# First version of a fused transformer block: banded 16-head attention, then a top-6 mixture of experts, as five hand-synchronised engine programs looping over four sequences

A Trainium2 kernel in raw Bass, reviewed for correctness before it was run.

## The reference

~~~python
import numpy as np
import jax
import jax.numpy as jnp
def _softmax(x, axis=-1):
    return jax.nn.softmax(x, axis=axis)
def _gelu(x):
    return jax.nn.gelu(x, approximate=True)
def _silu(x):
    return jax.nn.silu(x)
def _sigmoid(x):
    return jax.nn.sigmoid(x)
def _layernorm(x, axis=-1, eps=1e-05):
    m = jnp.mean(x, axis=axis, keepdims=True)
    v = jnp.var(x, axis=axis, keepdims=True)
    return (x - m) / jnp.sqrt(v + eps)
def _scatter_add(tgt, idx, src, axis=0):
    return tgt.at[idx].add(src)
def _segment_sum(src, seg, n):
    return jax.ops.segment_sum(src, seg, n)
kernel_name = 'mk_sandwich_d1_jaxref_r8_5a9215'
def setup_inputs(seed: int=0):
    np.random.seed(seed)
    _w = jnp.asarray
    def _L0_attn_setup():
        import jax, jax.numpy as jnp
        import numpy as np
        NUM_HEADS = 16
        WINDOW_SIZE = 32
        key = jax.random.key(seed)
        ks = jax.random.split(key, 5)
        B, S, H = (2, 256, 128)
        scale = 0.02
        return {'x': jax.random.normal(ks[0], (B, S, H), dtype=jnp.float32), 'Wq': jax.random.normal(ks[1], (H, H), dtype=jnp.float32) * scale, 'bq': jnp.zeros((H,), dtype=jnp.float32), 'Wk': jax.random.normal(ks[2], (H, H), dtype=jnp.float32) * scale, 'bk': jnp.zeros((H,), dtype=jnp.float32), 'Wv': jax.random.normal(ks[3], (H, H), dtype=jnp.float32) * scale, 'bv': jnp.zeros((H,), dtype=jnp.float32), 'Wo': jax.random.normal(ks[4], (H, H), dtype=jnp.float32) * scale, 'bo': jnp.zeros((H,), dtype=jnp.float32)}
    _L0_attn_in = _L0_attn_setup()
    def _L0_ffn_setup():
        import jax, jax.numpy as jnp
        import numpy as np
        B, S, H = (2, 256, 128)
        I = 64
        E_R, E_Z = (32, 8)
        E_T = E_R + E_Z
        K = 6
        SCALE = 2.5
        W_INIT = 0.02
        key = jax.random.key(seed)
        k0, k1, k2, k3 = jax.random.split(key, 4)
        return {'hidden_states': jax.random.normal(k0, (B, S, H), jnp.float32), 'classifier_weight': jax.random.normal(k1, (E_T, H), jnp.float32) * W_INIT, 'e_score_correction_bias': jnp.zeros((E_T,), jnp.float32), 'gate_up_proj': jax.random.normal(k2, (E_T, 2 * I, H), jnp.float32) * W_INIT, 'down_proj': jax.random.normal(k3, (E_R, H, I), jnp.float32) * W_INIT}
    _L0_ffn_in = _L0_ffn_setup()
    _d = {'L0_attn_x': _L0_attn_in['x'], 'L0_attn_Wq': _L0_attn_in['Wq'], 'L0_attn_bq': _L0_attn_in['bq'], 'L0_attn_Wk': _L0_attn_in['Wk'], 'L0_attn_bk': _L0_attn_in['bk'], 'L0_attn_Wv': _L0_attn_in['Wv'], 'L0_attn_bv': _L0_attn_in['bv'], 'L0_attn_Wo': _L0_attn_in['Wo'], 'L0_attn_bo': _L0_attn_in['bo'], 'L0_ffn_classifier_weight': _L0_ffn_in['classifier_weight'], 'L0_ffn_e_score_correction_bias': _L0_ffn_in['e_score_correction_bias'], 'L0_ffn_gate_up_proj': _L0_ffn_in['gate_up_proj'], 'L0_ffn_down_proj': _L0_ffn_in['down_proj']}
    _x0 = _d['L0_attn_x']
    _d['L0_attn_x'] = jax.random.normal(jax.random.fold_in(jax.random.key(seed), 1), (4, 512, 128), dtype=_x0.dtype)
    del _x0
    return _d
def reference(L0_attn_x, L0_attn_Wq, L0_attn_bq, L0_attn_Wk, L0_attn_bk, L0_attn_Wv, L0_attn_bv, L0_attn_Wo, L0_attn_bo, L0_ffn_classifier_weight, L0_ffn_e_score_correction_bias, L0_ffn_gate_up_proj, L0_ffn_down_proj):
    def _L0_attn_ref(x, Wq, bq, Wk, bk, Wv, bv, Wo, bo):
        import jax, jax.numpy as jnp
        import numpy as np
        NUM_HEADS = 16
        WINDOW_SIZE = 32
        B, S, Hs = x.shape
        nh = NUM_HEADS
        hd = Hs // nh
        half_w = WINDOW_SIZE // 2
        q = (x @ Wq + bq).reshape(B, S, nh, hd)
        k = (x @ Wk + bk).reshape(B, S, nh, hd)
        v = (x @ Wv + bv).reshape(B, S, nh, hd)
        scores = jnp.einsum('bqhd,bkhd->bhqk', q, k) / jnp.sqrt(jnp.asarray(hd, x.dtype))
        idx = jnp.arange(S)
        band = jnp.abs(idx[:, None] - idx[None, :]) <= half_w
        scores = jnp.where(band[None, None, :, :], scores, -jnp.inf)
        attn = jax.nn.softmax(scores, axis=-1)
        out = jnp.einsum('bhqk,bkhd->bqhd', attn, v).reshape(B, S, Hs)
        return out @ Wo + bo
    def _L0_ffn_ref(hidden_states, classifier_weight, e_score_correction_bias, gate_up_proj, down_proj):
        import jax, jax.numpy as jnp
        import numpy as np
        B, S, H = (2, 256, 128)
        I = 64
        E_R, E_Z = (32, 8)
        E_T = E_R + E_Z
        K = 6
        SCALE = 2.5
        W_INIT = 0.02
        orig_shape = hidden_states.shape
        x = hidden_states.reshape(-1, H).astype(jnp.float32)
        T = x.shape[0]
        logits = x @ classifier_weight.T
        scores = jax.nn.softmax(logits, axis=-1)
        _, topk_idx = jax.lax.top_k(scores + e_score_correction_bias[None, :], K)
        topk_w = jnp.take_along_axis(scores, topk_idx, axis=1) * SCALE
        w_full = jnp.zeros((T, E_T), jnp.float32).at[jnp.arange(T)[:, None], topk_idx].add(topk_w)
        zero_w = w_full[:, E_R:].sum(axis=-1, keepdims=True)
        out0 = x * zero_w
        routed_w = w_full[:, :E_R].T
        def body(out, xs):
            Wgu, Wd, we = xs
            gate, up = jnp.split(x @ Wgu.T, 2, axis=-1)
            y = jax.nn.silu(gate) * up @ Wd.T
            return (out + we[:, None] * y, None)
        out, _ = jax.lax.scan(body, out0, (gate_up_proj[:E_R], down_proj, routed_w))
        return out.reshape(orig_shape).astype(hidden_states.dtype)
    x = L0_attn_x
    x = x + _layernorm(_L0_attn_ref(_layernorm(x, axis=-1), L0_attn_Wq, L0_attn_bq, L0_attn_Wk, L0_attn_bk, L0_attn_Wv, L0_attn_bv, L0_attn_Wo, L0_attn_bo), axis=-1)
    x = x + _layernorm(_L0_ffn_ref(_layernorm(x, axis=-1), L0_ffn_classifier_weight, L0_ffn_e_score_correction_bias, L0_ffn_gate_up_proj, L0_ffn_down_proj), axis=-1)
    return x
_drawn_inputs = setup_inputs
def setup_inputs(seed=0):
    import zlib
    import numpy as np
    out = dict(_drawn_inputs(seed))
    spreads = {'L0_attn_bq': (0.0, 0.8),
     'L0_attn_bk': (0.0, 0.8),
     'L0_attn_bv': (0.0, 0.1),
     'L0_attn_bo': (0.0, 0.1),
     'L0_ffn_e_score_correction_bias': (0.0, 0.1)}
    factors = {'L0_attn_Wq': 8.0,
     'L0_attn_Wk': 8.0,
     'L0_ffn_classifier_weight': 8.0,
     'L0_ffn_gate_up_proj': 8.0,
     'L0_ffn_down_proj': 8.0}
    for name, (base, spread) in spreads.items():
        noise = np.random.default_rng([zlib.crc32(name.encode()), seed]).standard_normal(out[name].shape)
        drawn = base * np.exp(spread * noise) if base else spread * noise
        out[name] = jnp.asarray(drawn.astype(out[name].dtype))
    for name, factor in factors.items():
        out[name] = (out[name] * factor).astype(out[name].dtype)
    return out
~~~

## The kernel

A first version; none has passed the check yet.

The kernel runs the whole block on one core, with one sequence of 512 tokens per loop trip. Attention packs four heads per 32-partition group, scores 32-query blocks against 64 keys, adds the band mask through an identity matmul and gets the softmax denominators from extra mask columns beside V. The router stays in fp32 and picks six experts with max and match_replace. Experts run in pairs, with float32r operands split into high and low parts so that three products approach fp32 accuracy, and the engines are tied together by counting semaphores.

~~~python
from contextlib import ExitStack
import numpy as np
import concourse.bass as bass
from concourse import mybir
from concourse.alu_op_type import AluOpType as ALU
ACT = mybir.ActivationFunctionType
F32 = mybir.dt.float32
F32R = mybir.dt.float32r
BF16 = mybir.dt.bfloat16
AX_X = mybir.AxisListType.X
P = 128
HEADS, HD = 16, 8
HG = 4
HPG = HEADS // HG
HALF_W = 16
QB = 32
KW = QB + 2 * HALF_W
NEG = -1e30
EPS = 1e-5
EXPERTS, ROUTED, TOPK = 40, 32, 6
PAIRS = ROUTED // 2
INNER = 64
ROUTE_SCALE = 2.5
TAKEN, SENTINEL = 3e38, -3e38
def shape_constants(S):
    nb = S // QB
    ident = np.eye(P, dtype=np.float32)
    p = np.arange(P)
    qmask = ((p[:, None] // HD) % HPG == np.arange(HPG)).astype(np.float32)
    vmask = (p[:, None] // QB == np.arange(HPG)).astype(np.float32)
    sel = np.zeros((P, PAIRS, P), np.float32)
    for pair in range(PAIRS):
        for m in range(P):
            e = 2 * pair + m // INNER
            sel[[e, ROUTED + e], pair, m] = 1.0
    table = np.concatenate([ident, qmask, vmask], axis=1)
    q = np.arange(P) % QB
    band = np.zeros((P, nb, KW), np.float32)
    for b in range(nb):
        query, key = b * QB + q[:, None], b * QB - HALF_W + np.arange(KW)[None, :]
        seen = (np.abs(query - key) <= HALF_W) & (key >= 0) & (key < S)
        band[:, b] = np.where(seen, 0.0, NEG)
    return table, band.reshape(P, nb * KW), sel[0:2 * ROUTED].reshape(2 * ROUTED, PAIRS * P)
def build_block(nc, x, Wq, bq, Wk, bk, Wv, bv, Wo, bo, cls_w, cls_bias, w_gu, w_down, table, band, selector, out):
    NSEQ, S, _ = x.shape
    TILES = S // P
    NB = S // QB
    NC = NB + 1
    PAD = HALF_W
    GW = HPG * HD + HPG
    HALF = NB // 2
    scale = 1.0 / float(np.sqrt(HD))
    TW = P + 2 * HPG
    with ExitStack() as ctx:
        def sb(name, shape, dt=F32):
            return ctx.enter_context(nc.sbuf_tensor(name, shape, dt))
        def sem(name):
            return ctx.enter_context(nc.semaphore(name))
        def bank(name):
            return ctx.enter_context(nc.psum_tensor(name, [P, 512], F32))
        gate_ps, up_ps, route_ps, y_ps = bank("gate_ps"), bank("up_ps"), bank("route_ps"), bank("y_ps")
        score_ps = ctx.enter_context(nc.psum_tensor("score_ps", [P, 2, 512], F32))
        work_a, work_b = bank("work_a"), bank("work_b")
        table_sb = sb("table_sb", [P, TW])
        ident = table_sb[:, 0:P]
        qmask = table_sb[:, P:P + HPG]
        vmask = table_sb[:, P + HPG:TW]
        ident_bf = sb("ident_bf", [P, P], BF16)
        select = sb("select", [2 * ROUTED, PAIRS * P], F32R)
        band_sb = sb("band_sb", [P, NB * KW])
        band_bf = sb("band_bf", [P, NB * KW], BF16)
        minus_half = sb("minus_half", [P, TILES])
        eps_sb = sb("eps_sb", [P, TILES])
        wq_sb, wk_sb, wv_sb, wo_sb = (sb(n, [P, P]) for n in ("wq_sb", "wk_sb", "wv_sb", "wo_sb"))
        bq_sb, bk_sb, bv_sb = (sb(n, [P, 1]) for n in ("bq_sb", "bk_sb", "bv_sb"))
        bq_masked = sb("bq_masked", [P, HPG])
        bv_wide = sb("bv_wide", [P, P])
        bo_wide = sb("bo_wide", [P, P])
        out_bias = sb("out_bias", [P, P])
        cls_sb = sb("cls_sb", [EXPERTS, P])
        cls_t = sb("cls_t", [P, EXPERTS])
        cls_bias_sb = sb("cls_bias_sb", [P, EXPERTS])
        gu_hi, gu_lo = (sb(n, [P, PAIRS, 2, P], F32R) for n in ("gu_hi", "gu_lo"))
        down_hi, down_lo = (sb(n, [P, PAIRS, P], F32R) for n in ("down_hi", "down_lo"))
        x_all = sb("x_all", [P, NSEQ * TILES, P])
        res_all = sb("res_all", [P, NSEQ * TILES, P])
        stats = sb("stats", [P, TILES, 6])
        moments = sb("moments", [P, TILES, 2])
        var_eps = sb("var_eps", [P, TILES])
        rstd = sb("rstd", [P, TILES])
        xn = sb("xn", [P, TILES, P])
        xn_t = sb("xn_t", [P, S + 2 * PAD])
        q_blocks = sb("q_blocks", [P, NB, HPG, QB])
        k_t = sb("k_t", [P, S + 2 * PAD])
        v_blocks = sb("v_blocks", [P, NC, HG, GW])
        row_max = sb("row_max", [P, 2, HALF])
        shifted = sb("shifted", [P, 2, 2 * HALF * KW])
        probs = sb("probs", [P, 2, 2 * HALF * KW])
        probs_t = sb("probs_t", [P, HG, NB * KW])
        denom_inv = sb("denom_inv", [P, TILES, HG, HPG])
        heads_out = sb("heads_out", [P, TILES, P])
        heads_t = sb("heads_t", [P, S])
        attn = sb("attn", [P, TILES, P])
        attn_n = sb("attn_n", [P, TILES, P])
        x1 = sb("x1", [P, TILES, P])
        x2 = sb("x2", [P, TILES, P])
        x2_t = sb("x2_t", [P, S])
        x2_hi, x2_lo = sb("x2_hi", [P, S], F32R), sb("x2_lo", [P, S], F32R)
        r_max = sb("r_max", [P, TILES])
        r_shift = sb("r_shift", [P, TILES, EXPERTS])
        r_exp = sb("r_exp", [P, TILES, EXPERTS])
        r_sum = sb("r_sum", [P, TILES])
        r_inv = sb("r_inv", [P, TILES])
        r_score = sb("r_score", [P, TILES, EXPERTS])
        r_biased = sb("r_biased", [P, TILES, EXPERTS + 2])
        top8 = sb("top8", [P, TILES, 8])
        r_marked = sb("r_marked", [P, TILES, EXPERTS + 2])
        r_scaled = sb("r_scaled", [P, TILES, EXPERTS])
        r_weight = sb("r_weight", [P, TILES, EXPERTS])
        zero_w = sb("zero_w", [P, TILES])
        route_hl = sb("route_hl", [P, TILES, P], F32R)
        route_t = sb("route_t", [2 * ROUTED, S], F32R)
        silu_sb = sb("silu_sb", [P, 2, S])
        gated = sb("gated", [P, 2, S])
        hidden = sb("hidden", [P, 2, S])
        h_hi, h_lo = sb("h_hi", [P, 3, S], F32R), sb("h_lo", [P, 3, S], F32R)
        y_t = sb("y_t", [P, S])
        ffn = sb("ffn", [P, TILES, P])
        ffn_n = sb("ffn_n", [P, TILES, P])
        gu_rows = probs_t[:].rearrange("p g c -> p (g c)").rearrange("p (a s m) -> p a s m", a=PAIRS, s=2)
        down_rows = probs[:].rearrange("p u c -> p (u c)").rearrange("p (a m) -> p a m", a=PAIRS)
        selector_rows = res_all[0:2 * ROUTED].rearrange("p t h -> p (t h)")
        consts_in, small_in, gu_in, down_in, x_in, out_done = map(sem, (
            "consts_in", "small_in", "gu_in", "down_in", "x_in", "out_done"))
        pool_consts = sem("pool_consts")
        tables_ready = sem("tables_ready")
        turned = sem("turned")
        turned_hi = sem("turned_hi")
        turned_lo = sem("turned_lo")
        setup_pe = sem("setup_pe")
        setup_act = sem("setup_act")
        blocks_zero = sem("blocks_zero")
        pads_set = sem("pads_set")
        dve_step = sem("dve_step")
        pool_step = sem("pool_step")
        moments_ready, rstd_ready = sem("moments_ready"), sem("rstd_ready")
        xn_ready, xn_turned, xn_t_ready = sem("xn_ready"), sem("xn_turned"), sem("xn_t_ready")
        q_done, k_done, q_ready, k_ready = sem("q_done"), sem("k_done"), sem("q_ready"), sem("k_ready")
        v_done, v_ready = sem("v_done"), sem("v_ready")
        scores_done, shifted_ready, probs_ready, probs_t_ready = map(sem, (
            "scores_done", "shifted_ready", "probs_ready", "probs_t_ready"))
        pv_done, heads_ready, heads_turned, heads_t_ready, attn_done = map(sem, (
            "pv_done", "heads_ready", "heads_turned", "heads_t_ready", "attn_done"))
        x2_ready, x2_turned, x2_t_ready, x2_hi_ready, x2_lo_ready = map(sem, (
            "x2_ready", "x2_turned", "x2_t_ready", "x2_hi_ready", "x2_lo_ready"))
        logits_done, r_shift_ready, r_exp_ready, route_ready, route_turned, route_t_ready = map(sem, (
            "logits_done", "r_shift_ready", "r_exp_ready", "route_ready", "route_turned", "route_t_ready"))
        gate_done, up_done, route_wide, silu_ready, gated_ready, hidden_ready = map(sem, (
            "gate_done", "up_done", "route_wide", "silu_ready", "gated_ready", "hidden_ready"))
        h_hi_ready, h_lo_ready, down_done = map(sem, ("h_hi_ready", "h_lo_ready", "down_done"))
        y_t_ready, y_turned, res_ready = map(sem, ("y_t_ready", "y_turned", "res_ready"))
        GU_BANKS, DOWN_BANKS = 2 * PAIRS // 4, PAIRS // 4
        STAGES = [(gp, hf) for gp in range(HG // 2) for hf in range(2)]
        SMALL = 10
        block = ctx.enter_context(nc.Block())
        @block.sync
        def _(sp):
            sp.dma_start(x_all[:], x.rearrange("s (j p) h -> p (s j) h", p=P)).then_inc(x_in, 16)
            sp.dma_start(table_sb[:], table).then_inc(consts_in, 16)
            sp.dma_start(band_sb[:], band).then_inc(consts_in, 16)
            sp.dma_start(selector_rows, selector).then_inc(consts_in, 16)
            for dst, src in ((wq_sb, Wq), (wk_sb, Wk), (wv_sb, Wv), (wo_sb, Wo)):
                sp.dma_start(dst[:], src).then_inc(small_in, 16)
            for dst, src in ((bq_sb, bq), (bk_sb, bk), (bv_sb, bv)):
                sp.dma_start(dst[:], src.rearrange("(p a) -> p a", a=1)).then_inc(small_in, 16)
            sp.dma_start(bo_wide[:], bo.partition_broadcast(P)).then_inc(small_in, 16)
            sp.dma_start(cls_bias_sb[:], cls_bias.partition_broadcast(P)).then_inc(small_in, 16)
            sp.dma_start(cls_sb[:], cls_w).then_inc(small_in, 16)
            gu = w_gu[0:ROUTED].rearrange("(p e) (s i) h -> e i p s h", e=2, s=2)
            for e in range(2):
                for s in range(2):
                    sp.dma_start(gu_rows[INNER * e:INNER * (e + 1), :, s, :], gu[e, :, :, s, :]).then_inc(gu_in, 16)
            sp.dma_start(down_rows.rearrange("h p (e i) -> h (p e) i", e=2),
                         w_down.rearrange("e h i -> h e i")).then_inc(down_in, 16)
            with sp.Fori(0, NSEQ) as s:
                sp.wait_ge(res_ready, s + 1)
                sp.dma_start(out[bass.ds(s, 1)].rearrange("a (j p) h -> p (a j) h", p=P),
                             res_all[:, bass.ds(s * TILES, TILES), :]).then_inc(out_done, 16)
            sp.wait_ge(out_done, 16 * NSEQ)
        @block.gpsimd
        def _(pool):
            pool.memset(minus_half[:], -0.5).then_inc(pool_consts, 1)
            pool.memset(eps_sb[:], EPS).then_inc(pool_consts, 1)
            pool.memset(route_hl[:, :, 2 * ROUTED:].bitcast(F32), 0.0).then_inc(pool_consts, 1)
            pool.memset(r_biased[:], SENTINEL).then_inc(pool_consts, 1)
            pool.memset(v_blocks[:], 0.0).then_inc(blocks_zero, 1)
            for t in (xn_t, k_t):
                pool.memset(t[:, 0:PAD], 0.0).then_inc(pads_set, 1)
                pool.memset(t[:, S + PAD:S + 2 * PAD], 0.0).then_inc(pads_set, 1)
            pool.wait_ge(pool_consts, 4)
            def inverse_deviation(s, k):
                pool.wait_ge(moments_ready, s * 4 + k)
                pool.tensor_tensor(var_eps[:], moments[:, :, 1], eps_sb[:], ALU.add).then_inc(pool_step, 1)
                pool.wait_ge(pool_step, s * 4 + k)
                pool.tensor_tensor(rstd[:], var_eps[:], minus_half[:], ALU.pow).then_inc(rstd_ready, 1)
            def x2_low(s):
                pool.wait_ge(x2_t_ready, s + 1)
                pool.wait_ge(x2_hi_ready, s + 1)
                pool.tensor_tensor(x2_lo[:], x2_t[:], x2_hi[:].bitcast(F32), ALU.subtract).then_inc(x2_lo_ready, 1)
            def hidden_low(s, p):
                n = s * PAIRS + p
                pool.wait_ge(h_hi_ready, n + 1)
                if p >= 3:
                    pool.wait_ge(down_done, n - 2)
                pool.tensor_tensor(h_lo[:, p % 3, :], hidden[:, p % 2, :], h_hi[:, p % 3, :].bitcast(F32),
                                   ALU.subtract).then_inc(h_lo_ready, 1)
            with pool.Fori(0, NSEQ) as s:
                for k in (1, 2, 3):
                    inverse_deviation(s, k)
                x2_low(s)
                for p in range(PAIRS):
                    hidden_low(s, p)
                inverse_deviation(s, 4)
        @block.scalar
        def _(act):
            for n in range(GU_BANKS):
                act.wait_ge(turned, n + 1)
                act.activation(gu_hi[:, 2 * n:2 * n + 2].rearrange("p a s m -> p (a s m)"),
                               (work_a, work_b)[n % 2][:], ACT.Copy).then_inc(turned_hi, 1)
            for n in range(DOWN_BANKS):
                act.wait_ge(turned, GU_BANKS + n + 1)
                act.activation(down_hi[:, 4 * n:4 * n + 4].rearrange("p a m -> p (a m)"),
                               (work_a, work_b)[n % 2][:], ACT.Copy).then_inc(turned_hi, 1)
            act.wait_ge(tables_ready, 1)
            act.wait_ge(small_in, 16 * SMALL)
            act.wait_ge(pads_set, 4)
            def turn_xn(s):
                act.wait_ge(xn_turned, s + 1)
                act.activation(xn_t[:, PAD:PAD + S], work_a[:], ACT.Copy).then_inc(xn_t_ready, 1)
            def queries_keys(s):
                act.wait_ge(q_done, s + 1)
                for h in range(HPG):
                    act.activation(q_blocks[:, :, h, :], work_b[:].rearrange("p (b q) -> p b q", b=NB), ACT.Identity, bias=bq_masked[:, h:h + 1],
                                   scale=qmask[:, h:h + 1]).then_inc(q_ready, 1)
                act.wait_ge(k_done, s + 1)
                act.activation(k_t[:, PAD:PAD + S], work_a[:], ACT.Identity, bias=bk_sb[:, 0:1]).then_inc(k_ready, 1)
            def values(s):
                act.wait_ge(v_done, s + 1)
                for h in range(HPG):
                    keys = slice(QB * h, QB * (h + 1))
                    act.activation(v_blocks[keys, :, :, HD * h:HD * (h + 1)],
                                   score_ps[keys].rearrange("p a c -> p (a c)")[:, 0:NC * HG * HD].rearrange(
                                       "p (c g d) -> p c g d", c=NC, g=HG), ACT.Copy).then_inc(v_ready, 1)
            def exponentials(s, u):
                n = s * len(STAGES) + u
                act.wait_ge(shifted_ready, n + 1)
                if u >= 2:
                    act.wait_ge(probs_t_ready, n - 1)
                act.activation(probs[:, u % 2, :], shifted[:, u % 2, :], ACT.Exp, scale=scale).then_inc(probs_ready, 1)
            def turn_heads(s):
                act.wait_ge(heads_turned, s + 1)
                act.activation(heads_t[:], score_ps[:, 0, :], ACT.Copy).then_inc(heads_t_ready, 1)
            def turn_x2(s):
                act.wait_ge(x2_turned, s + 1)
                act.activation(x2_hi[:], work_a[:], ACT.Copy).then_inc(x2_hi_ready, 1)
                act.activation(x2_t[:], work_a[:], ACT.Copy).then_inc(x2_t_ready, 1)
            def route_exp(s):
                act.wait_ge(r_shift_ready, s + 1)
                act.activation(r_exp[:], r_shift[:], ACT.Exp).then_inc(r_exp_ready, 1)
            def turn_route(s):
                act.wait_ge(route_turned, s + 1)
                act.activation(route_t[:], work_a[0:2 * ROUTED, :], ACT.Copy).then_inc(route_t_ready, 1)
            def silu(s, p):
                n = s * PAIRS + p
                act.wait_ge(gate_done, n + 1)
                if p >= 2:
                    act.wait_ge(gated_ready, n - 1)
                act.activation(silu_sb[:, p % 2, :], gate_ps[:], ACT.Silu).then_inc(silu_ready, 1)
            def hidden_high(s, p):
                n = s * PAIRS + p
                act.wait_ge(hidden_ready, n + 1)
                if p >= 3:
                    act.wait_ge(down_done, n - 2)
                act.activation(h_hi[:, p % 3, :], hidden[:, p % 2, :], ACT.Copy).then_inc(h_hi_ready, 1)
            def take_y(s):
                act.wait_ge(down_done, (s + 1) * PAIRS)
                act.activation(y_t[:], y_ps[:], ACT.Copy).then_inc(y_t_ready, 1)
            with act.Fori(0, NSEQ) as s:
                turn_xn(s)
                queries_keys(s)
                values(s)
                for u in range(len(STAGES)):
                    exponentials(s, u)
                turn_heads(s)
                turn_x2(s)
                route_exp(s)
                turn_route(s)
                for p in range(PAIRS):
                    silu(s, p)
                    if p >= 1:
                        hidden_high(s, p - 1)
                hidden_high(s, PAIRS - 1)
                take_y(s)
        @block.vector
        def _(dve):
            steps = [0]
            def ordered(ins):
                steps[0] += 1
                ins.then_inc(dve_step, 1)
                dve.wait_ge(dve_step, steps[0])
            dve.wait_ge(x_in, 16)
            dve.wait_ge(consts_in, 48)
            dve.tensor_copy(ident_bf[:], ident).then_inc(tables_ready, 1)
            dve.tensor_copy(band_bf[:], band_sb[:]).then_inc(tables_ready, 1)
            dve.tensor_copy(select[:], selector_rows).then_inc(tables_ready, 1)
            dve.wait_ge(blocks_zero, 1)
            for h in range(HPG):
                dve.tensor_copy(v_blocks[:, :, :, HPG * HD + h],
                                vmask[:, h:h + 1].unsqueeze(1).broadcast_to([P, NC, HG])).then_inc(tables_ready, 1)
            dve.wait_ge(small_in, 16 * SMALL)
            dve.tensor_scalar(bq_masked[:], qmask, bq_sb[:, 0:1], None, ALU.mult).then_inc(tables_ready, 1)
            dve.tensor_copy(bv_wide[:], bv_sb[:, 0:1].broadcast_to([P, P])).then_inc(tables_ready, 1)
            for n in range(GU_BANKS):
                dve.wait_ge(turned_hi, n + 1)
                dve.tensor_tensor(gu_lo[:, 2 * n:2 * n + 2].rearrange("p a s m -> p (a s m)"),
                                  (work_a, work_b)[n % 2][:],
                                  gu_hi[:, 2 * n:2 * n + 2].rearrange("p a s m -> p (a s m)").bitcast(F32),
                                  ALU.subtract).then_inc(turned_lo, 1)
            for n in range(DOWN_BANKS):
                dve.wait_ge(turned_hi, GU_BANKS + n + 1)
                dve.tensor_tensor(down_lo[:, 4 * n:4 * n + 4].rearrange("p a m -> p (a m)"),
                                  (work_a, work_b)[n % 2][:],
                                  down_hi[:, 4 * n:4 * n + 4].rearrange("p a m -> p (a m)").bitcast(F32),
                                  ALU.subtract).then_inc(turned_lo, 1)
            dve.wait_ge(setup_pe, 1)
            dve.tensor_tensor(out_bias[:], score_ps[:, 0, 0:P], bo_wide[:], ALU.add).then_inc(setup_act, 1)
            dve.tensor_copy(cls_t[:], score_ps[:, 1, 0:EXPERTS]).then_inc(setup_act, 1)
            dve.wait_ge(setup_act, 2)
            dve.wait_ge(pool_consts, 4)
            def statistics(s, tile):
                for j in range(TILES):
                    last = dve.bn_stats(stats[:, j, :], tile(j))
                ordered(last)
                for j in range(TILES):
                    last = dve.bn_aggr(moments[:, j, :], stats[:, j, :])
                last.then_inc(moments_ready, 1)
            def normalise(s, k, dst, tile):
                dve.wait_ge(moments_ready, s * 4 + k)
                dve.wait_ge(rstd_ready, s * 4 + k)
                for j in range(TILES):
                    last = dve.tensor_scalar(dst[:, j, :], tile(j), moments[:, j, 0:1], rstd[:, j:j + 1],
                                             ALU.subtract, ALU.mult)
                return last
            def x_tile(s):
                return lambda j: x_all[:, bass.ds(s * TILES + j, 1), :].rearrange("p a h -> p (a h)")
            def first_norm(s):
                statistics(s, x_tile(s))
                normalise(s, 1, xn, x_tile(s)).then_inc(xn_ready, 1)
            def blocks_of(t, u):
                return t[:, u % 2, :].rearrange("p (g b k) -> p g b k", g=2, b=HALF)
            def shift_scores(s, u):
                n = s * len(STAGES) + u
                dve.wait_ge(scores_done, n + 1)
                found = score_ps[:].rearrange("p g (b k) -> p g b k", b=HALF)
                ordered(dve.tensor_reduce(row_max[:], found, AX_X, ALU.max))
                if u >= 2:
                    dve.wait_ge(probs_ready, n - 1)
                dve.tensor_tensor(blocks_of(shifted, u), found,
                                  row_max[:].unsqueeze(3).broadcast_to([P, 2, HALF, KW]),
                                  ALU.subtract).then_inc(shifted_ready, 1)
            def turn_probs(s, u):
                gp, hf = STAGES[u]
                dve.wait_ge(probs_ready, s * len(STAGES) + u + 1)
                dve.transpose(probs_t[:, 2 * gp:2 * gp + 2, hf * HALF * KW:(hf + 1) * HALF * KW],
                              probs[:, u % 2, :].rearrange("p (g c) -> p g c", g=2)).then_inc(probs_t_ready, 1)
            def divide_heads(s):
                dve.wait_ge(pv_done, s + 1)
                half = TILES // 2
                for i, ps in enumerate((work_a, work_b)):
                    last = dve.reciprocal(denom_inv[:, half * i:half * i + half],
                                          ps[:, 0:half * HG * GW].rearrange("p (j g c) -> p j g c", j=half, g=HG)[
                                              :, :, :, HPG * HD:])
                ordered(last)
                for i, ps in enumerate((work_a, work_b)):
                    last = dve.tensor_tensor(
                        heads_out[:, half * i:half * i + half, :].rearrange("p j (g h d) -> p (j g) h d", g=HG, h=HPG),
                        ps[:, 0:half * HG * GW].rearrange("p (j g c) -> p (j g) c", j=half, g=HG)[
                            :, :, 0:HPG * HD].rearrange("p a (h d) -> p a h d", h=HPG),
                        denom_inv[:, half * i:half * i + half].rearrange("p j g h -> p (j g) h").unsqueeze(
                            3).broadcast_to([P, half * HG, HPG, HD]),
                        ALU.mult)
                last.then_inc(heads_ready, 1)
            def attention_norm(s):
                dve.wait_ge(attn_done, s + 1)
                ordered(dve.tensor_tensor(attn[:], score_ps[:, 1, :].rearrange("p (j h) -> p j h", j=TILES),
                                             out_bias[:].unsqueeze(1).broadcast_to([P, TILES, P]), ALU.add))
                statistics(s, lambda j: attn[:, j, :])
                ordered(normalise(s, 2, attn_n, lambda j: attn[:, j, :]))
                ordered(dve.tensor_tensor(x1[:], x_all[:, bass.ds(s * TILES, TILES), :], attn_n[:], ALU.add))
                statistics(s, lambda j: x1[:, j, :])
                normalise(s, 3, x2, lambda j: x1[:, j, :]).then_inc(x2_ready, 1)
            def wide(t, n):
                return t[:].unsqueeze(2).broadcast_to([P, TILES, n])
            def route(s):
                dve.wait_ge(logits_done, s + 1)
                logits = work_b[:, 0:TILES * EXPERTS].rearrange("p (j e) -> p j e", j=TILES)
                ordered(dve.tensor_reduce(r_max[:], logits, AX_X, ALU.max))
                dve.tensor_tensor(r_shift[:], logits, wide(r_max, EXPERTS), ALU.subtract).then_inc(r_shift_ready, 1)
                dve.wait_ge(r_exp_ready, s + 1)
                ordered(dve.tensor_reduce(r_sum[:], r_exp[:], AX_X, ALU.add))
                ordered(dve.reciprocal(r_inv[:], r_sum[:]))
                ordered(dve.tensor_tensor(r_score[:], r_exp[:], wide(r_inv, EXPERTS), ALU.mult))
                dve.tensor_scalar(r_scaled[:], r_score[:], ROUTE_SCALE, None, ALU.mult)
                ordered(dve.tensor_tensor(r_biased[:, :, 0:EXPERTS], r_score[:],
                                             cls_bias_sb[:].unsqueeze(1).broadcast_to([P, TILES, EXPERTS]), ALU.add))
                for j in range(TILES):
                    last = dve.max(top8[:, j, :], r_biased[:, j, 0:EXPERTS])
                ordered(last)
                ordered(dve.memset(top8[:, :, TOPK:8], SENTINEL))
                for j in range(TILES):
                    last = dve.match_replace(r_marked[:, j, :], top8[:, j, :], r_biased[:, j, :], TAKEN)
                ordered(last)
                ordered(dve.scalar_tensor_tensor(out=r_weight[:], in0=r_marked[:, :, 0:EXPERTS], scalar=TAKEN,
                                                    in1=r_scaled[:], op0=ALU.is_equal, op1=ALU.mult))
                dve.tensor_reduce(zero_w[:], r_weight[:, :, ROUTED:EXPERTS], AX_X, ALU.add)
                ordered(dve.tensor_copy(route_hl[:, :, 0:ROUTED], r_weight[:, :, 0:ROUTED]))
                dve.tensor_tensor(route_hl[:, :, ROUTED:2 * ROUTED], r_weight[:, :, 0:ROUTED],
                                  route_hl[:, :, 0:ROUTED].bitcast(F32), ALU.subtract).then_inc(route_ready, 1)
            def gate_up(s, p):
                n = s * PAIRS + p
                dve.wait_ge(silu_ready, n + 1)
                dve.wait_ge(up_done, n + 1)
                dve.tensor_tensor(gated[:, p % 2, :], silu_sb[:, p % 2, :], up_ps[:], ALU.mult).then_inc(gated_ready, 1)
                dve.wait_ge(gated_ready, n + 1)
                dve.wait_ge(route_wide, n + 1)
                if p >= 2:
                    dve.wait_ge(h_lo_ready, n - 1)
                dve.tensor_tensor(hidden[:, p % 2, :], gated[:, p % 2, :], route_ps[:],
                                  ALU.mult).then_inc(hidden_ready, 1)
            def last_norm(s):
                dve.wait_ge(y_turned, s + 1)
                for j in range(TILES):
                    last = dve.scalar_tensor_tensor(out=ffn[:, j, :], in0=x2[:, j, :], scalar=zero_w[:, j:j + 1],
                                                    in1=work_b[:, P * j:P * (j + 1)], op0=ALU.mult, op1=ALU.add)
                ordered(last)
                statistics(s, lambda j: ffn[:, j, :])
                ordered(normalise(s, 4, ffn_n, lambda j: ffn[:, j, :]))
                dve.tensor_tensor(res_all[:, bass.ds(s * TILES, TILES), :], x1[:], ffn_n[:],
                                  ALU.add).then_inc(res_ready, 1)
            with dve.Fori(0, NSEQ) as s:
                steps[0] = 0
                dve.sem_clear(dve_step)
                first_norm(s)
                shift_scores(s, 0)
                for u in range(1, len(STAGES)):
                    shift_scores(s, u)
                    turn_probs(s, u - 1)
                turn_probs(s, len(STAGES) - 1)
                divide_heads(s)
                attention_norm(s)
                route(s)
                for p in range(PAIRS):
                    gate_up(s, p)
                last_norm(s)
        @block.tensor
        def _(pe):
            def turn_bank(n, tiles):
                if n >= 2:
                    pe.wait_ge(turned_hi, n - 1)
                    pe.wait_ge(turned_lo, n - 1)
                for i, t in enumerate(tiles):
                    last = pe.transpose((work_a, work_b)[n % 2][:, P * i:P * (i + 1)], t, ident)
                last.then_inc(turned, 1)
            pe.wait_ge(consts_in, 48)
            pe.wait_ge(gu_in, 64)
            for n in range(GU_BANKS):
                turn_bank(n, [gu_rows[:, 2 * n + i // 2, i % 2, :] for i in range(4)])
            pe.wait_ge(down_in, 16)
            for n in range(DOWN_BANKS):
                turn_bank(GU_BANKS + n, [down_rows[:, 4 * n + i, :] for i in range(4)])
            pe.wait_ge(tables_ready, 9)
            pe.wait_ge(small_in, 16 * SMALL)
            pe.matmul(score_ps[:, 0, 0:P], bv_wide[:], wo_sb[:], start=True, stop=True)
            pe.transpose(score_ps[:, 1, 0:EXPERTS], cls_sb[:], ident[0:EXPERTS, 0:EXPERTS]).then_inc(setup_pe, 1)
            pe.wait_ge(setup_act, 2)
            pe.wait_ge(pads_set, 4)
            def turn_tiles(ps, src):
                for j in range(TILES):
                    last = pe.transpose(ps[:, P * j:P * (j + 1)], src[:, j, :], ident)
                return last
            def turn_xn(s):
                pe.wait_ge(xn_ready, s + 1)
                turn_tiles(work_a, xn).then_inc(xn_turned, 1)
            def queries_keys(s):
                pe.wait_ge(xn_t_ready, s + 1)
                pe.matmul(work_b[:], wq_sb[:], xn_t[:, PAD:PAD + S], start=True, stop=True).then_inc(q_done, 1)
                pe.matmul(work_a[:], wk_sb[:], xn_t[:, PAD:PAD + S], start=True, stop=True).then_inc(k_done, 1)
            def values(s):
                for c in range(NC):
                    for h in range(HPG):
                        last = pe.matmul(score_ps[QB * h:QB * (h + 1), c * QB // 512, c * QB % 512:c * QB % 512 + QB],
                                         xn_t[:, QB * c:QB * (c + 1)],
                                         wv_sb[:].rearrange("i (g h d) -> i g h d", g=HG, h=HPG)[:, :, h, :],
                                         start=True, stop=True, skip_group_check=True)
                last.then_inc(v_done, 1)
            def scores(s, u):
                gp, hf = STAGES[u]
                n = s * len(STAGES) + u
                if u == 0:
                    pe.wait_ge(q_ready, 4 * (s + 1))
                    pe.wait_ge(k_ready, s + 1)
                    pe.wait_ge(v_ready, HPG * (s + 1))
                else:
                    pe.wait_ge(shifted_ready, n)
                for i in range(2):
                    pe.matmul(score_ps[:, i, :], ident_bf[:], band_bf[:, hf * 512:(hf + 1) * 512],
                              start=True, stop=False, skip_group_check=True)
                for b in range(HALF):
                    for i in range(2):
                        rows = slice(QB * (2 * gp + i), QB * (2 * gp + i + 1))
                        at = QB * (hf * HALF + b)
                        last = pe.matmul(score_ps[:, i, KW * b:KW * (b + 1)], q_blocks[rows, hf * HALF + b].rearrange("p h q -> p (h q)"),
                                         k_t[rows, at:at + KW], start=False, stop=True, skip_group_check=True)
                last.then_inc(scores_done, 1)
            def mix_values(s):
                pe.wait_ge(probs_t_ready, (s + 1) * len(STAGES))
                for j in range(TILES):
                    ps = (work_a, work_b)[j // (TILES // 2)]
                    for g in range(HG):
                        col = ((j % (TILES // 2)) * HG + g) * GW
                        for side in range(2):
                            for r in range(4):
                                b = 4 * j + r
                                at = b * KW + side * QB
                                last = pe.matmul(ps[QB * r:QB * (r + 1), col:col + GW], probs_t[:, g, at:at + QB],
                                                 v_blocks[:, b + side, g, :], start=(side == 0), stop=(side == 1),
                                                 skip_group_check=True)
                last.then_inc(pv_done, 1)
            def project_heads(s):
                pe.wait_ge(heads_ready, s + 1)
                turn_tiles(score_ps[:, 0, :], heads_out).then_inc(heads_turned, 1)
                pe.wait_ge(heads_t_ready, s + 1)
                for j in range(TILES):
                    last = pe.matmul(score_ps[:, 1, P * j:P * (j + 1)], heads_t[:, P * j:P * (j + 1)], wo_sb[:],
                                     start=True, stop=True)
                last.then_inc(attn_done, 1)
            def router(s):
                pe.wait_ge(x2_ready, s + 1)
                turn_tiles(work_a, x2).then_inc(x2_turned, 1)
                pe.wait_ge(x2_t_ready, s + 1)
                for j in range(TILES):
                    last = pe.matmul(work_b[:, EXPERTS * j:EXPERTS * (j + 1)], x2_t[:, P * j:P * (j + 1)], cls_t[:],
                                     start=True, stop=True)
                last.then_inc(logits_done, 1)
                pe.wait_ge(route_ready, s + 1)
                for j in range(TILES):
                    last = pe.transpose(work_a[:, P * j:P * (j + 1)], route_hl[:, j, :].bitcast(F32), ident)
                last.then_inc(route_turned, 1)
            def three_products(ps, w_hi, w_lo, a_hi, a_lo, start, stop):
                pe.matmul(ps, w_hi, a_hi, start=start, stop=False)
                pe.matmul(ps, w_hi, a_lo, start=False, stop=False)
                return pe.matmul(ps, w_lo, a_hi, start=False, stop=stop)
            def expert_up(s, p):
                n = s * PAIRS + p
                if p >= 1:
                    pe.wait_ge(silu_ready, n)
                three_products(gate_ps[:], gu_hi[:, p, 0, :], gu_lo[:, p, 0, :], x2_hi[:], x2_lo[:],
                               True, True).then_inc(gate_done, 1)
                if p >= 1:
                    pe.wait_ge(gated_ready, n)
                three_products(up_ps[:], gu_hi[:, p, 1, :], gu_lo[:, p, 1, :], x2_hi[:], x2_lo[:],
                               True, True).then_inc(up_done, 1)
                if p >= 1:
                    pe.wait_ge(hidden_ready, n)
                pe.matmul(route_ps[:], select[:, P * p:P * (p + 1)], route_t[:], start=True,
                          stop=True).then_inc(route_wide, 1)
            def expert_down(s, p):
                n = s * PAIRS + p
                pe.wait_ge(h_hi_ready, n + 1)
                pe.wait_ge(h_lo_ready, n + 1)
                three_products(y_ps[:], down_hi[:, p, :], down_lo[:, p, :], h_hi[:, p % 3, :], h_lo[:, p % 3, :],
                               p == 0, p == PAIRS - 1).then_inc(down_done, 1)
            def turn_y(s):
                pe.wait_ge(y_t_ready, s + 1)
                for j in range(TILES):
                    last = pe.transpose(work_b[:, P * j:P * (j + 1)], y_t[:, P * j:P * (j + 1)], ident)
                last.then_inc(y_turned, 1)
            with pe.Fori(0, NSEQ) as s:
                turn_xn(s)
                queries_keys(s)
                values(s)
                for u in range(len(STAGES)):
                    scores(s, u)
                mix_values(s)
                project_heads(s)
                router(s)
                pe.wait_ge(x2_hi_ready, s + 1)
                pe.wait_ge(x2_lo_ready, s + 1)
                pe.wait_ge(route_t_ready, s + 1)
                for p in range(PAIRS):
                    expert_up(s, p)
                    if p >= 2:
                        expert_down(s, p - 2)
                expert_down(s, PAIRS - 2)
                expert_down(s, PAIRS - 1)
                turn_y(s)
_INS = ["L0_attn_x", "L0_attn_Wq", "L0_attn_bq", "L0_attn_Wk", "L0_attn_bk", "L0_attn_Wv", "L0_attn_bv",
        "L0_attn_Wo", "L0_attn_bo", "L0_ffn_classifier_weight", "L0_ffn_e_score_correction_bias",
        "L0_ffn_gate_up_proj", "L0_ffn_down_proj"]
def kernel(**inputs):
    import concourse.bacc as bacc
    from concourse.bass_utils import run_bass_kernel_spmd
    nc = bacc.Bacc("TRN2", target_bir_lowering=False, num_devices=1)
    arrays = {f"in_{name}": np.ascontiguousarray(inputs[name]) for name in _INS}
    shape = inputs["L0_attn_x"].shape
    arrays["table"], arrays["band"], arrays["selector"] = shape_constants(shape[1])
    args = [nc.dram_tensor(name, a.shape, mybir.dt.from_np(a.dtype), kind="ExternalInput").ap()
            for name, a in arrays.items()]
    out = nc.dram_tensor("out", shape, F32, kind="ExternalOutput").ap()
    build_block(nc, *args, out)
    r = run_bass_kernel_spmd(nc, [arrays], core_ids=[0])
    return r.results[0]["out"]
~~~

## The check

The check is the build for the chip, then a run in the instruction-level simulator with its race detector on. The run must end, and the outputs must be finite and agree with the reference within bounds. The ways it can end:

A. it passes
B. a data race: two accesses to the same memory (SBUF, PSUM or DRAM) that nothing orders, a PSUM bank conflict among them
C. a semaphore race: a wait that different increments can meet, or an increment or clear that is not ordered with a wait and can change what the wait sees
D. deadlock or hang: instructions wait on each other for ever, whether the build finds the cycle, the simulator stops, or the run times out
E. NaN or inf turns up in an output or on the way
F. wrong values: finite, but they differ from the reference by more than the check allows
G. a read of memory that was never written or still holds another tile's data, or an access out of bounds
H. the build refuses the kernel: no space, an operand or instruction that the hardware rules do not allow, or a check of the builder such as low-precision accumulation
I. the chip stops the program with an error

## The review, before the run

**Space.** The SBUF tensors sum to about 200.8 kB per partition. The Trainium skill's "SBUF — State Buffer" gives about 208 KiB usable, so they fit. PSUM is exactly eight banks: four expert banks, two for `score_ps`, and `work_a` and `work_b`.

**Setup.**
- `turn_bank` waits for `turned_hi` and `turned_lo` at n-1 before it reuses a bank, so bank n-2 has been drained by both readers.
- `GU_BANKS` is 8, so the down banks keep the same parity.
- `tables_ready` reaches 3+4+2 = 9, as PE expects. `small_in` is 10 DMAs and 160.
- ACT waits only for `tables_ready` 1 but later reads `bq_masked`, which is increment 8. `q_done` comes from PE after its wait for 9, so this is ordered.
- The staging views over `probs_t`, `probs` and `res_all` are read before their owners first write them; `setup_pe`, which PE increments after its wait for `tables_ready` 9 and DVE waits for before the loop, closes this.

**Attention.**
- `score_ps` is reused at u=0 after `q_ready` 4(s+1), `k_ready` and `v_ready` 4(s+1). Later stages wait for `shifted_ready` n, which is stage n-1 drained.
- `probs` slot u%2 is rewritten after `probs_t_ready` n-1, and `shifted` after `probs_ready` n-1. Both are exactly stage u-2. Stages 0 and 1 of a new trip are ordered through DVE's program order.
- The band matmul starts the whole bank, then the blocks accumulate. The two row groups of a stage write different banks, so the two row tiles of one stage do not share a bank.
- In `mix_values`, side 0 starts and side 1 adds with only other quadrants in between. By the Trainium skill's "PSUM — Partial Sum Buffer" the clear covers bank × quadrant, so no open sum is lost.
- Key columns at 32b..32b+63 are keys 32b-16..32b+47, which are chunks b and b+1. Pads are zeroed and masked. Every row sees its own key, so denominators are positive.

**Experts.**
- `gate_ps`, `up_ps` and `route_ps` wait for `silu_ready`, `gated_ready` and `hidden_ready` at n.
- `hidden` has two slots and DVE waits for `h_lo_ready` n-1. Pool took its own step after `h_hi_ready`, so ACT's read is covered too.
- `h_hi` and `h_lo` have three slots, with `down_done` n-2. PE runs `expert_down` two pairs behind, so no cycle forms. Trip edges are covered by `take_y` waiting for 16(s+1).

**Same-engine dependences.** The Trainium skill's "VectorE: DVE Perf Modes" says the drain does not protect a read after a write. Each such DVE pair has `ordered`, a self-wait or a round trip. Examples are `bn_stats` to `bn_aggr`, `row_max`, every router step, and `gated` through `gated_ready`. Pool waits for `pool_step` between `var_eps` and `pow`.

**Counters.** `moments_ready`, `rstd_ready` and `pool_step` advance four per trip and are waited as s*4+k. `dve_step` is cleared each trip. Only DVE increments or waits on it, and its last increment is waited for before the back edge.

**Values.**
- `bv` is folded in as bv·Wo + bo, valid because the weights sum to one.
- Gate and up halves, pair packing and the selector rows (high at e, low at 32+e) match the reference.
- The two sentinel entries of `top8` match the two spare columns of `r_biased`, so exactly six experts are marked.
- Only low×low products are dropped.
- -1e30 stays finite and its exponential is zero.
- Every PSUM column that is read has been written, including 17·32 = 544 columns for V.

**Least trusted.** The builder's acceptance of several forms is the weakest point: matmul operands and outputs that start at partition 96 with an inferred tile position, the three-dimensional moving operand in `values`, and the fp32 `dve.transpose` over `[P, 2, 512]`. The skill allows starts at 96. Next comes `dve.sem_clear(dve_step)` inside the loop.

Chances: A 54%, B 6%, C 7%, D 3%, E 2%, F 8%, G 3%, H 16%, I 1%.

Forecast: A

## The result

The version passed the check.

## Why

The only evidence is one pass. No earlier version and no run with a part left out is shown, so each slip below is reasoned from the code and not run.

**Score banks.** PE fills both banks of `score_ps`, and DVE reads them twice, in the row maximum and the subtract. With n = 4s+u, later stages start at `pe.wait_ge(shifted_ready, n)`, which means the subtract of the stage before has finished. A wait one lower would let PE's band matmul write while DVE still reads the bank.

**Accumulation.** The band product opens each bank with `start=True`, and the block products add with `start=False`. A start on a block product would overwrite the mask and give weight to keys outside the window.

In `mix_values` the `side` loop stands inside the `g` loop, so both halves of a sum land in a quadrant before the next group clears its bits there. With `side` outside `g`, a later start would clear the earlier group's bits, and side 1 would replace side 0.

**Work banks.** Each trip, `work_a` holds turned xn, K, half the mixed values, turned x2 and turned routes. PE's next write waits in turn for `xn_t_ready`, then `q_ready` and `k_ready`, then DVE's chain from `heads_ready` to `x2_ready`, then `x2_t_ready` with `route_ready`. Before the experts PE also waits for `route_t_ready`, so the next trip's xn cannot overrun the copy into `route_t`. The last tenant of `work_b`, y, is read by `last_norm` before DVE's next `xn_ready`.

**DVE's own counter.** One trip makes 24 `ordered` calls. `steps[0] = 0` and `dve.sem_clear(dve_step)` restart the count, and increment 24 is waited for before the final add of the trip. Without the clear, the second trip would begin at 24 and every wait would already be met, so a read such as that of `row_max` would follow its write with nothing between them.

**Expert pipeline.** With n = 16s+p, slot p%3 of `h_hi` and `h_lo` is rewritten after `down_done` reaches n-2, which includes pair n-3, the slot's former holder. A wait for n-3 would not include that product, and the order would then rest on PE's program order alone, which puts `expert_down` of p-3 before the `expert_up` of p that `hidden_ready` of p depends on. Across trips, ACT passes `take_y` first, and Pool follows ACT through `h_hi_ready`.

The lag in `expert_down(s, p - 2)` also keeps the engines from blocking each other. On ACT, `hidden_high` for pair p comes after `silu` for pair p+1. If PE ran `expert_down` for pair p right after `expert_up` for p, it would come before `expert_up` for p+1. PE would then wait for `h_hi_ready` of p, while ACT waited in `silu` for `gate_done` of p+1.

**Setup.** `consts_in`, `small_in` and `gu_in` are each shared by several DMAs, but every wait asks for the full total: 48, 160 and 64. The weights staged in `probs_t` and `probs` are read by PE before `setup_pe`, which DVE passes before the loop.

**Router.** `dve.memset(top8[:, :, TOPK:8], SENTINEL)` turns ranks seven and eight into values found only in the two spare columns. Without it, eight experts would be marked.

The pass does not show the numeric margin, nor which waits are strictly needed.

## On a chip

The pass leaves open the chip's own float32r rounding and its activation tables, for which no run on a chip is shown. It also leaves open the change from a 128-row band matmul to 32-row block matmuls in one PSUM bank. The PSUM page that the review names reports collisions for different row tiles of one tiling mode, and here the row tiles of a stage write separate banks, but that page does not measure a change of mode.

## The review in hindsight

The forecast was right. What supported it was turning waits into stage and pair numbers: "Both are exactly stage u-2", "`down_done` n-2", and the check that `take_y` covers the trip edge. Its reading of `dve_step` also closed the only counter that is cleared.

There is a real gap. The review traced `work_a` and `work_b` through setup, but inside the loop it gave no account of their tenants in each trip, though these banks hold the most different tenants in a trip. The waits that protect them are in the code, among them `xn_t_ready`, `q_ready`, `k_ready`, `x2_ready`, `x2_t_ready`, `route_ready` and `route_t_ready`.

The place it trusted least, the builder's acceptance of some operand forms, could not be settled from the code alone. The passing build settled it.

## What to carry to other kernels

In a hand-synchronised loop, turn every reuse wait into the number of the stage it proves finished, and do this again for the first stages of the next trip, where guards such as `if p >= 3` fall away. Where engines pipeline with a lag, write out each engine's order and check that no wait needs work its own engine issues later. Where groups share a PSUM bank, check that no start falls in the same bank and quadrant between the parts of an open sum.
